# Macaron layer: FP4 feed-forward, gated scan attention, second FP4 feed-forward

A Trainium2 kernel in raw Bass, and a series of changes to it. Each change is traced through the code, then its result is given.

The kernel holds `x_tok` on chip as 16 tiles of 128 tokens and handles them as `PAIRS` = 8 pairs, or as `CHUNKS` = 4 chunks of 512 tokens in the attention part. `ffn(0)` runs on pairs 0 to 7, the attention follows, and `ffn(PAIRS)` runs the feed-forward again as pairs 8 to 15; `steps` pipelines each pass as `k` = 0 to 9, with `k` = 2 to 5 in a hardware loop. The tensor engine multiplies and transposes, the scalar engine evaluates functions and copies out of PSUM, and gpsimd and the vector engine share norms, block scaling and elementwise products. Most per-pair buffers have two slots chosen by the pair's parity, and PSUM banks are reused between the feed-forward and the attention. Counting semaphores, one per stage, order every producer before its consumer and every reader before a slot or bank is overwritten.

## The inputs

The reference program's inputs, by name, type and shape:

~~~text
L0_attn_x: float32 [8, 256, 128]
L0_attn_gamma: float32 [128]
L0_attn_wq: float32 [128, 128]
L0_attn_wk: float32 [128, 128]
L0_attn_wv: float32 [128, 128]
L0_attn_wa: float32 [128, 256]
L0_attn_wg: float32 [128, 128]
L0_attn_wo: float32 [128, 128]
L0_ffn_w_gate: float32 [352, 128]
L0_ffn_w_up: float32 [352, 128]
L0_ffn_w_down: float32 [128, 352]
~~~

## The kernel

This version passes the check below. Parts that the changes do not touch are left out, as marked.

~~~python
from contextlib import ExitStack
import concourse.bass as bass
import numpy as np
from concourse import mybir
ALU = mybir.AluOpType
ACT = mybir.ActivationFunctionType
AX = mybir.AxisListType
F32 = mybir.dt.float32
BF16 = mybir.dt.bfloat16
P = 128
BANK = 512
BLOCK = 16
EPS = 1e-5
SIXTH = float(np.float32(1.0 / 6.0))
SCALE_MIN = 1e-12
TIE_DOWN = 1.0 + 2.0 ** -22
SQUARE_SCALE = float(2.0 ** 11 / np.sqrt(6.0))
MAGIC = float(2 ** 15 * round(4.0 / 3.0 * 2 ** 22 / 2 ** 15))
TO_INTEGER = float(1.5 * 2 ** 23)
TINY = 1e-18
def wait(eng, sem, value):
    if isinstance(value, int) and value <= 0:
        return
    eng.wait_ge(sem, value)
def macaron(nc, x, gamma, wq, wk, wv, wa, wg, wo, w_gate, w_up, w_down, out):
    B, N, D = x.shape
    I = w_gate.shape[0]
    assert D == P and N == 2 * P
    TILES = B * N // P
    PAIRS = TILES // 2
    XB = 2 * D // BLOCK
    HB = 2 * I // BLOCK
    PD = 2 * D
    PI = 2 * I
    CH = [(c, min(P, I - c)) for c in range(0, I, P)]
    NCH = len(CH)
    GU_COLS = 2 * NCH * D
    W_COLS = GU_COLS + I
    REST = CH[-1][1]
    LOADS = 4
    TL = TILES // LOADS
    CHUNK = BANK
    CHUNKS = B * N // CHUNK
    SEQS = CHUNK // N
    CHUNK_TILES = CHUNK // P
    x_v = x.rearrange("b (s p) d -> p (b s) d", p=P)
    out_v = out.rearrange("b (s p) d -> p (b s) d", p=P)
    with ExitStack() as ctx:
        def sb(name, shape, dt=F32):
            return ctx.enter_context(nc.sbuf_tensor(name, shape, dt))
        def sem(name):
            return ctx.enter_context(nc.semaphore(name))
        psum = ctx.enter_context(nc.psum_tensor("psum", [P, 8, BANK], F32))
# ... lines 54 to 101 left out
        L = B * N
# ... lines 103 to 121 left out
        GATE, UP, XT, HT, DOWN = 0, 2, 4, 5, 7
        A_RI, A_QK, A_VG = (0, 3), (1, 5), (2, 6)
        A_XT = 4
        A_OUT = (5, 6, 7, 5)
# ... lines 126 to 176 left out
        h_scaled = sem("h_scaled")
        h_inverse = sem("h_inverse")
        h_valued = sem("h_valued")
        h_squared = sem("h_squared")
        h_added = sem("h_added")
        h_rounded = sem("h_rounded")
        h_fp4ed = sem("h_fp4ed")
        last_valued = sem("last_valued")
        last_fp4ed = sem("last_fp4ed")
        h_turned = sem("h_turned")
        h_T_ready = sem("h_T_ready")
        down_ready = sem("down_ready")
        ffn_added = sem("ffn_added")
        a_normed = sem("a_normed")
        a_turned = sem("a_turned")
        a_T_ready = sem("a_T_ready")
        projected = sem("projected")
        a_squared = sem("a_squared")
        real_ready = sem("real_ready")
        qk_copied = sem("qk_copied")
        gate_ready = sem("gate_ready")
# ... lines 198 to 227 left out
        attn_added = sem("attn_added")
        def wait_apart(eng, sem, value):
            eng.wait_ge(consts, 1)
            eng.wait_ge(sem, value)
        def there(k):
            return not isinstance(k, int) or 0 <= k < PAIRS
        def steps(eng, first, step):
            for k in range(2):
                step(first + k, k, k)
            with eng.Fori((first + 2) // 2, (first + PAIRS - 2) // 2) as j:
                for s in range(2):
                    step(2 * j + s, 2 * j + (s - first), s)
            for k in range(PAIRS - 2, PAIRS + 2):
                step(first + k, k, k % 2)
        def blocks(ap, n):
            return ap.rearrange("p (b k) -> p b k", k=BLOCK)
        def spread(ap, n):
            return ap.unsqueeze(2).to_broadcast([P, n, BLOCK])
        def deferred(i):
            return isinstance(i, int) and i >= PAIRS - 2
        def last(i):
            return isinstance(i, int) and i == 2 * PAIRS - 1
        def value_h(eng, tensor, i, slot, valued):
            eng.wait_ge(h_inverse, i + 1)
            tensor.tensor_tensor(blocks(h_val[:, slot, :], HB), blocks(hid[:, slot, :], HB),
                                 spread(h_inv[:, slot, :], HB), ALU.mult).then_inc(valued, 1)
        def fp4_h(eng, tensor, i, slot, fp4ed):
            eng.wait_ge(h_rounded, i + 1)
            eng.wait_ge(h_turned, i + 1)
            tensor.tensor_tensor(blocks(h_fp4[:, slot, :], HB), blocks(h_round[:, slot, :], HB),
                                 spread(h_nscale[:, slot, :], HB), ALU.mult).then_inc(fp4ed, 1)
        block = ctx.enter_context(nc.Block())
        @block.sync
        def _(sp):
            for n in range(LOADS):
                sp.dma_start(x_tok[:, n * TL:(n + 1) * TL, :], x_v[:, n * TL:(n + 1) * TL, :]).then_inc(x_in[n], 16)
                if n == 0:
                    sp.dma_start(w_raw[:, NCH * D:(2 * NCH - 1) * D].rearrange("p (c k) -> p c k", k=D),
                                 w_up[0:(NCH - 1) * P, :].rearrange("(c p) k -> p c k", p=P)).then_inc(w_in, 16)
                    sp.dma_start(w_raw[0:REST, (2 * NCH - 1) * D:2 * NCH * D], w_up[(NCH - 1) * P:I, :]).then_inc(w_in, 16)
            sp.dma_start(gamma_col[:, :], gamma.rearrange("(p o) -> p o", o=1)).then_inc(gamma_in, 16)
            for n, w in enumerate((wq, wk, wv, wg)):
                sp.dma_start(proj_raw[:, 2 + n, :], w).then_inc(proj_in, 16)
            sp.dma_start(proj_raw[:, 0:2, :], wa.rearrange("k (c n) -> k c n", c=2)).then_inc(proj_in, 16)
            sp.dma_start(wo_sb[:, :], wo).then_inc(proj_in, 16)
            with sp.Fori(0, PAIRS) as i:
                sp.wait_ge(ffn_added, PAIRS + 3 + i)
                sp.dma_start(out_v[:, bass.ds(2 * i, 2), :], x_tok[:, bass.ds(2 * i, 2), :]).then_inc(out_done, 16)
            sp.wait_ge(out_done, 16 * PAIRS)
        @block.tensor
        def _(pe):
# ... lines 279 to 285 left out
            def gate_up_mm(i, slot, t):
                if t == 0:
                    pe.wait_ge(x_T_ready, i + 1)
                    wait(pe, hid_ready, i)
                nc.tensor.matmul(psum[:, GATE + t, 0:I], x_T[:, slot, t * P:(t + 1) * P], gate_T[:, :],
                                 start=True, stop=True)
                nc.tensor.matmul(psum[:, UP + t, 0:I], x_T[:, slot, t * P:(t + 1) * P], up_T[:, :],
                                 start=True, stop=True).then_inc(gate_up, 1)
            def turn_h(i, slot):
                if last(i):
                    pe.wait_ge(last_fp4ed, 1)
                else:
                    pe.wait_ge(h_fp4ed, i + 1)
                pe.wait_ge(h_T_ready, i + 1)
                for t in range(2):
                    for c, (at, n) in enumerate(CH):
                        mm = nc.tensor.transpose(psum[0:n, HT + t, c * P:(c + 1) * P],
                                                 h_fp4[:, slot, t * I + at:t * I + at + n], ident[:, :])
                mm.then_inc(h_turned, 1)
            def down_mm(i, slot):
                pe.wait_ge(h_T_ready, i + 2)
# ... lines 307 to 313 left out
            def ffn(first):
                def step(i, k, slot):
                    if there(k + 1):
                        turn_x(i + 1, 1 - slot)
                    if there(k - 2):
                        turn_h(i - 2, slot)
                    if there(k + 1):
                        gate_up_mm(i + 1, 1 - slot, 0)
                    if there(k - 2):
                        down_mm(i - 2, slot)
                    if there(k + 1):
                        gate_up_mm(i + 1, 1 - slot, 1)
                    if first > 0 and isinstance(k, int) and k == 1:
                        pe.wait_ge(attn_added, CHUNKS)
                    if first == 0 and isinstance(k, int) and k == PAIRS - 2:
                        turn_a(0, 0)
                    if first == 0 and isinstance(k, int) and k == PAIRS - 1:
                        pe.wait_ge(proj_ready, 1)
                        project(0, 0)
                    if first == 0 and isinstance(k, int) and k == PAIRS:
                        turn_a(1, 1)
                turn_x(first, 0)
                if first == 0:
                    pe.wait_ge(w_ready, 2)
                else:
                    pe.wait_ge(kv_ready, PAIRS)
                    pe.wait_ge(q_gate_ready, PAIRS)
                for t in range(2):
                    gate_up_mm(first, 0, t)
                if first == 0:
                    turn_down_weights()
                    pe.wait_ge(w_ready, 4)
                    pe.wait_ge(ht_pad, 1)
                else:
                    project_out(2)
                    project_out(3)
                steps(pe, first, step)
            def turn_down_weights():
                pe.wait_ge(w_fp4ed, 2)
                for c, (at, n) in enumerate(CH):
                    mm = nc.tensor.transpose(psum[0:n, DOWN, c * P:(c + 1) * P],
                                             w_raw[:, GU_COLS + at:GU_COLS + at + n], ident[:, :])
                mm.then_inc(w_turned, 1)
# ... lines 357 to 363 left out
            def project(i, slot):
# ... lines 365 to 368 left out
                wait(pe, y_half_ready, i - 1)
                wait(pe, gate_ready, i - 1)
                wait(pe, kv_ready, i - 1)
                for bank, half, w in ((A_RI, 0, 0), (A_RI, 1, 1), (A_QK, 0, 2), (A_QK, 1, 3), (A_VG, 0, 4), (A_VG, 1, 5)):
                    mm = nc.tensor.matmul(psum[:, bank[slot], half * N:(half + 1) * N], proj_w[:, w, :],
                                          a_T[:, slot, :], start=True, stop=True)
                mm.then_inc(projected, 1)
            def project_out(c):
                pe.wait_ge(y_ready, c + 1)
                wait(pe, attn_added, c - 2)
                for t in range(CHUNK_TILES):
                    at = c * CHUNK + t * P
                    mm = nc.tensor.matmul(psum[:, A_OUT[c], t * D:(t + 1) * D], y_out[:, at:at + P], wo_sb[:, :],
                                          start=True, stop=True)
                mm.then_inc(attn_out, 1)
# ... lines 384 to 392 left out
            for i in range(1, PAIRS):
# ... lines 394 to 396 left out
                if i + 2 < PAIRS:
                    turn_a(i + 2, i % 2)
            pe.wait_ge(kv_ready, PAIRS)
            pe.wait_ge(gate_ready, PAIRS)
            project_out(0)
            project_out(1)
            ffn(PAIRS)
        @block.scalar
        def _(act):
            def square_weights(n, a, b):
                act.wait_ge(w_valued, n)
                nc.scalar.activation(w_sq[:, a:b], w_raw[:, a:b], ACT.Square, scale=SQUARE_SCALE).then_inc(w_squared, 1)
            def turned_weights():
                act.wait_ge(w_turned, 1)
                nc.scalar.copy(gate_T[:, :], psum[:, GATE, 0:I]).then_inc(w_ready, 1)
                act.wait_ge(w_turned, 2)
                nc.scalar.copy(up_T[:, :], psum[:, GATE + 1, 0:I]).then_inc(w_ready, 1)
            def down_weights():
                act.wait_ge(w_turned, 3)
                nc.scalar.copy(down_T[:, 0:NCH - 1, :], psum[:, DOWN, 0:(NCH - 1) * P].rearrange("p (c n) -> p c n", n=D)
                               ).then_inc(w_ready, 1)
                nc.scalar.copy(down_T[0:REST, NCH - 1, :], psum[0:REST, DOWN, (NCH - 1) * P:NCH * P]).then_inc(w_ready, 1)
            def copy_a(i, slot):
                act.wait_ge(a_turned, i + 1)
                wait(act, projected, i - 1)
                nc.scalar.copy(a_T[:, slot, :], psum[:, A_XT, 0:PD]).then_inc(a_T_ready, 1)
            def silu_of_gate(slot):
                nc.scalar.activation(gate[:, slot, :], psum[:, A_VG[slot], N:2 * N], ACT.Silu).then_inc(gate_ready, 1)
            def take(i, slot):
                act.wait_ge(projected, i + 1)
                wait(act, kv_ready, i - 1)
                wait(act, q_gate_ready, i - 1)
                wait(act, radius2_ready, i - 1)
                nc.scalar.copy(qk[:, slot, :, :].rearrange("p h n -> p (h n)"), psum[:, A_QK[slot], :]).then_inc(qk_copied, 1)
                nc.scalar.activation(a_sq[:, slot, :, :].rearrange("p h n -> p (h n)"), psum[:, A_RI[slot], :],
                                     ACT.Square).then_inc(a_squared, 1)
                if not deferred(i):
                    silu_of_gate(slot)
            def norm_x(i, k, slot, first):
                if slot == 0:
                    wait_apart(act, norm_ready, k + 2 if first == 0 else k + 2 + 2 * (CHUNKS + PAIRS))
                for t in range(2):
                    at = bass.ds(2 * k + t, 1)
                    nc.scalar.activation(x_norm[:, slot, t * D:(t + 1) * D], x_tok[:, at, :].rearrange("p a b -> p (a b)"),
                                         ACT.Identity, scale=norm_scale[:, at], bias=norm_shift[:, at]
                                         ).then_inc(x_normed, 1)
            def square_x(i, slot):
                act.wait_ge(x_valued, i + 1)
                nc.scalar.activation(x_sq[:, slot, :], x_val[:, slot, :], ACT.Square,
                                     scale=SQUARE_SCALE).then_inc(x_squared, 1)
            def copy_x(i, slot):
                act.wait_ge(x_turned, i + 1)
                wait(act, gate_up, 2 * i - 2)
                nc.scalar.copy(x_T[:, slot, :], xT_ps).then_inc(x_T_ready, 1)
            def silu_gate(i, slot):
                act.wait_ge(gate_up, 2 * i + 2)
                nc.scalar.activation(silu[:, slot, :, :], gate_ps, ACT.Silu).then_inc(silu_ready, 1)
            def square_h(i, slot):
                if last(i):
                    act.wait_ge(last_valued, 1)
                else:
                    act.wait_ge(h_valued, i + 1)
                nc.scalar.activation(h_sq[:, slot, :], h_val[:, slot, :], ACT.Square,
                                     scale=SQUARE_SCALE).then_inc(h_squared, 1)
            def copy_h(i, slot):
                act.wait_ge(h_turned, i + 3)
                act.wait_ge(down_ready, i + 1)
                nc.scalar.copy(h_T[:, slot, :, :, :].rearrange("p t c k -> p t (c k)"), hT_ps).then_inc(h_T_ready, 1)
            def ffn(first):
                def step(i, k, slot):
                    if there(k + 2):
                        norm_x(i + 2, k + 2, slot, first)
                    if there(k + 1):
                        copy_x(i + 1, 1 - slot)
                    if there(k - 1):
                        square_h(i - 1, 1 - slot)
                    if there(k - 2):
                        copy_h(i - 2, slot)
                    if there(k + 2):
                        square_x(i + 2, slot)
                    if there(k + 1):
                        silu_gate(i + 1, 1 - slot)
                    if first == 0 and isinstance(k, int) and k == PAIRS - 2:
                        copy_a(0, 0)
                    if first == 0 and isinstance(k, int) and k == PAIRS:
                        take(0, 0)
                        copy_a(1, 1)
                norm_x(first, 0, 0, first)
                norm_x(first + 1, 1, 1, first)
                if first == 0:
                    square_weights(1, 0, GU_COLS)
                square_x(first, 0)
                square_x(first + 1, 1)
                if first == 0:
                    turned_weights()
                copy_x(first, 0)
                if first == 0:
                    square_weights(2, GU_COLS, W_COLS)
                silu_gate(first, 0)
                if first == 0:
                    down_weights()
                steps(act, first, step)
# ... lines 499 to 506 left out
            copy_a(3, 1)
            take(1, 1)
            with act.Fori(1, PAIRS // 2 - 1) as j:
                i = 2 * j
                for s in range(2):
                    take(i + s, s)
                    copy_a(i + s + 2, s)
            def root(c):
                act.wait_ge(radius2_ready, 2 * c + 2)
                r = radius[:, c * CHUNK:(c + 1) * CHUNK]
                nc.scalar.activation(r, r, ACT.Sqrt).then_inc(radius_ready, 1)
            root(0)
            root(1)
            take(PAIRS - 2, 0)
            root(2)
            take(PAIRS - 1, 1)
            root(3)
            act.wait_ge(consts, 4)
            for c in range(CHUNKS):
                at = bass.ds(c * CHUNK, CHUNK)
                act.wait_ge(denom_ready, c + 1)
                nc.scalar.activation(recip[:, at], denom[:, at], ACT.Ln, bias=tiny[:, 0:1]).then_inc(log_ready, 1)
            for c in range(CHUNKS):
                at = bass.ds(c * CHUNK, CHUNK)
                act.wait_ge(log_ready, c + 1)
                nc.scalar.activation(recip[:, at], recip[:, at], ACT.Exp, scale=-1.0).then_inc(recip_ready, 1)
            for c in range(CHUNKS):
                at = bass.ds(c * CHUNK, CHUNK)
                act.wait_ge(tangent_ready, c + 1)
                nc.scalar.activation(turns[:, at], tangent[:, at], ACT.Arctan, scale=-2.0).then_inc(atan_ready, 1)
                act.wait_ge(denom_ready, c + 1)
                nc.scalar.activation(radius[:, at], radius[:, at], ACT.Tanh, scale=0.5).then_inc(tanh_ready, 1)
            act.wait_ge(kv_ready, PAIRS)
            act.wait_ge(q_gate_ready, PAIRS - 2)
            silu_of_gate(0)
            silu_of_gate(1)
            for c in range(CHUNKS):
                at = bass.ds(c * CHUNK, CHUNK)
                act.wait_ge(frac_ready, c + 1)
                nc.scalar.activation(cosine[:, at], turns[:, at], ACT.Abs).then_inc(abs_ready, 1)
                nc.scalar.activation(sine[:, at], turns[:, at], ACT.Sin, scale=float(2 * np.pi)).then_inc(sin_ready, 1)
                act.wait_ge(abs_ready, c + 1)
                nc.scalar.activation(cosine[:, at], cosine[:, at], ACT.Sin, scale=float(-2 * np.pi),
                                     bias=half_pi[:, 0:1]).then_inc(cos_ready, 1)
            ffn(PAIRS)
        @block.gpsimd
        def _(pool):
            def layer_norm_scale(c, first):
                n = CHUNK_TILES
                at = slice(c * n, (c + 1) * n)
                count = c + 1 if first == 0 else CHUNKS + PAIRS + c + 1
                turned = c + 1 if first == 0 else CHUNKS + c + 1
                pool.wait_ge(varied, turned * n)
                nc.gpsimd.tensor_scalar(norm_sq[:, at], mean_var[:, at, 1], EPS, None, ALU.add).then_inc(norm_squared, 1)
                nc.gpsimd.tensor_scalar(norm_shift[:, at], mean_var[:, at, 0], -1.0, None, ALU.mult).then_inc(mean_turned, 1)
                pool.wait_ge(norm_squared, count)
                nc.gpsimd.tensor_tensor(norm_scale[:, at], norm_sq[:, at], minus_half[:, 0:n], ALU.pow).then_inc(norm_ready, 1)
                pool.wait_ge(mean_turned, turned)
                pool.wait_ge(norm_ready, 2 * count - 1)
                nc.gpsimd.tensor_tensor(norm_shift[:, at], norm_shift[:, at], norm_scale[:, at], ALU.mult
                                        ).then_inc(norm_ready, 1)
            def value_x(i, slot):
                pool.wait_ge(x_inverse, i + 1)
                nc.gpsimd.tensor_tensor(blocks(x_val[:, slot, :], XB), blocks(x_norm[:, slot, :], XB),
                                        spread(x_inv[:, slot, :], XB), ALU.mult).then_inc(x_valued, 1)
            def fp4_x(i, slot):
                pool.wait_ge(x_rounded, i + 1)
                wait(pool, x_turned, i - 1)
                nc.gpsimd.tensor_tensor(blocks(x_fp4[:, slot, :], XB), blocks(x_round[:, slot, :], XB),
                                        spread(x_nscale[:, slot, :], XB), ALU.mult).then_inc(x_fp4ed, 1)
            def attn_norm_scale(i, slot, varied):
                at = bass.ds(2 * i, 2)
                wait_apart(pool, pair_varied[0], varied)
                wait_apart(pool, pair_varied[1], varied)
                nc.gpsimd.tensor_scalar(pair_sq[:, slot, :], pair_mean_var[:, slot, :, 1], D + EPS, EPS * EPS,
                                        ALU.mult, ALU.add).then_inc(norm_squared, 1)
                nc.gpsimd.tensor_copy(mean[:, at], pair_mean_var[:, slot, :, 0]).then_inc(norm_ready, 1)
                pool.wait_ge(norm_squared, i + (CHUNKS + 1))
                nc.gpsimd.tensor_tensor(norm_scale[:, at], pair_sq[:, slot, :], minus_half[:, 0:2], ALU.pow
                                        ).then_inc(norm_ready, 1)
            def ffn(first):
                def step(i, k, slot):
                    if there(k + 2):
                        value_x(i + 2, slot)
                    if there(k) and not last(i):
                        value_h(pool, nc.gpsimd, i, slot, h_valued)
                    if there(k + 2):
                        fp4_x(i + 2, slot)
                    if there(k - 1) and not last(i - 1):
                        fp4_h(pool, nc.gpsimd, i - 1, 1 - slot, h_fp4ed)
                    if there(k - 2) and first == 0:
                        attn_norm_scale(i - 2, slot, i + 1)
                    if first > 0 and isinstance(k, int) and k < 2:
                        layer_norm_scale(2 + k, PAIRS)
                for s in range(2):
                    value_x(first + s, s)
                if first > 0:
                    layer_norm_scale(1, PAIRS)
                for s in range(2):
                    fp4_x(first + s, s)
                if first == 0:
                    for c in range(1, CHUNKS):
                        layer_norm_scale(c, 0)
                    pool.wait_ge(gamma_in, 16)
                    nc.gpsimd.tensor_scalar(gamma_s[:, :], gamma_col[:, :], float(np.float32(np.sqrt(D))), None, ALU.mult
                                            ).then_inc(gamma_ready, 1)
                steps(pool, first, step)
            nc.gpsimd.memset(warm[:, :], 0.0).then_inc(warm_zero, 1)
            nc.gpsimd.memset(ident[:, :], 0.0).then_inc(ident_zero, 1)
            nc.gpsimd.memset(minus_half[:, :], -0.5).then_inc(consts, 1)
            nc.gpsimd.memset(half_pi[:, :], float(np.pi / 2)).then_inc(consts, 1)
            nc.gpsimd.memset(tiny[:, :], TINY).then_inc(consts, 1)
            nc.gpsimd.memset(zeros[:, :], 0.0).then_inc(consts, 1)
            pool.wait_ge(ident_zero, 1)
            nc.gpsimd.affine_select(out=ident[:, :], in_=ident[:, :], compare_op=ALU.not_equal, fill=1.0,
                                    base=0, pattern=[[-1, P]], channel_multiplier=1).then_inc(ident_ready, 1)
            pool.wait_ge(consts, 1)
            layer_norm_scale(0, 0)
            ffn(0)
            def square_sum(i, slot):
                at = bass.ds(i * N, N)
                pool.wait_ge(a_squared, i + 1)
                nc.gpsimd.tensor_tensor(radius[:, at], a_sq[:, slot, 0, :], a_sq[:, slot, 1, :], ALU.add
                                        ).then_inc(radius2_ready, 1)
            def gate_q(i, slot):
                at = bass.ds(i * N, N)
                pool.wait_ge(qk_copied, i + 1)
                pool.wait_ge(gate_ready, i + 1)
                nc.gpsimd.tensor_tensor(q_gate[:, at], qk[:, slot, 0, :], gate[:, slot, :], ALU.mult
                                        ).then_inc(q_gate_ready, 1)
            with pool.Fori(0, PAIRS // 2 - 1) as j:
                i = 2 * j
                for s in range(2):
                    square_sum(i + s, s)
                    gate_q(i + s, s)
            square_sum(PAIRS - 2, 0)
            square_sum(PAIRS - 1, 1)
            for c in range(CHUNKS):
                at = bass.ds(c * CHUNK, CHUNK)
                pool.wait_ge(recip_ready, c + 1)
                pool.wait_ge(y_half_ready, 2 * c + 2)
                nc.gpsimd.tensor_tensor(y_half[:, at], y_half[:, at], recip[:, at], ALU.mult).then_inc(t0_ready, 1)
            for c in range(CHUNKS):
                at = bass.ds(c * CHUNK, CHUNK)
                pool.wait_ge(atan_ready, c + 1)
                nc.gpsimd.tensor_scalar(turns[:, at], turns[:, at], float(1.0 / np.pi), 0.0, ALU.mult, ALU.add
                                        ).then_inc(turn_ready, 1)
            gate_q(PAIRS - 2, 0)
            gate_q(PAIRS - 1, 1)
            def turn_kv(c):
                at = bass.ds(c * CHUNK, CHUNK)
                pool.wait_ge(sin_ready, c + 1)
                nc.gpsimd.tensor_tensor(y_half[:, at], kv[:, at], sine[:, at], ALU.mult).then_inc(kv_turned, 1)
                pool.wait_ge(cos_ready, c + 1)
                nc.gpsimd.tensor_tensor(denom[:, at], kv[:, at], cosine[:, at], ALU.mult).then_inc(kv_turned, 1)
            def sine_back(c):
                at = bass.ds(c * CHUNK, CHUNK)
                pool.wait_ge(scanned, 2 * c + 1)
                nc.gpsimd.tensor_tensor(y_half[:, at], sine[:, at], tangent[:, at], ALU.mult).then_inc(sin_back, 1)
            turn_kv(0)
            for c in range(CHUNKS):
# ... lines 668 to 674 left out
        def _(dve):
# ... lines 676 to 682 left out
            dve.sem_inc(h_turned, 2)
            nc.vector.memset(psum[REST:P, HT:HT + 2, (NCH - 1) * P:NCH * P], 0.0).then_inc(ht_pad, 1)
            nc.vector.memset(w_raw[REST:P, (NCH - 1) * D:NCH * D], 0.0).then_inc(w_pad, 1)
            nc.vector.memset(w_raw[REST:P, (2 * NCH - 1) * D:2 * NCH * D], 0.0).then_inc(w_pad, 1)
# ... lines 687 to 693 left out
            def normed(out, t):
                at = bass.ds(t, 1)
                return nc.vector.tensor_scalar(out, x_tok[:, at, :].rearrange("p a b -> p (a b)"),
                                               mean[:, at], norm_scale[:, at], ALU.subtract, ALU.mult)
            def block_amax(amax, src, n):
                return nc.vector.tensor_reduce(amax, blocks(src, n), AX.X, ALU.max, apply_absolute_value=True)
            def block_scale(amax, nscale, inv, scaled):
                nc.vector.tensor_scalar(nscale, amax, -SIXTH, -SCALE_MIN, ALU.mult, ALU.min).then_inc(scaled, 1)
                nc.vector.tensor_scalar(inv, amax, SIXTH * TIE_DOWN, SCALE_MIN * TIE_DOWN, ALU.mult, ALU.max
                                        ).then_inc(scaled, 1)
            def round_add(out, sq, val):
                return nc.vector.scalar_tensor_tensor(out=out, in0=sq, scalar=MAGIC, in1=val, op0=ALU.add, op1=ALU.add)
            def round_subtract(out, sq):
                return nc.vector.scalar_tensor_tensor(out=out, in0=sq, scalar=MAGIC, in1=out, op0=ALU.add, op1=ALU.subtract)
            def amax_x(i, slot):
                dve.wait_ge(x_normed, 2 * i + 2)
                block_amax(x_amax[:, slot, :], x_norm[:, slot, :], XB).then_inc(x_amaxed, 1)
            def scale_x(i, slot):
                dve.wait_ge(x_amaxed, i + 1)
                wait(dve, x_fp4ed, i - 1)
                block_scale(x_amax[:, slot, :], x_nscale[:, slot, :], x_inv[:, slot, :], x_scaled)
            def invert_x(i, slot):
                dve.wait_ge(x_scaled, 2 * i + 2)
                nc.vector.reciprocal(x_inv[:, slot, :], x_inv[:, slot, :]).then_inc(x_inverse, 1)
            def add_x(i, slot):
                dve.wait_ge(x_squared, i + 1)
                round_add(x_round[:, slot, :], x_sq[:, slot, :], x_val[:, slot, :]).then_inc(x_added, 1)
            def subtract_x(i, slot):
                dve.wait_ge(x_added, i + 1)
                round_subtract(x_round[:, slot, :], x_sq[:, slot, :]).then_inc(x_rounded, 1)
            def hidden(i, slot):
                dve.wait_ge(silu_ready, i + 1)
                nc.vector.tensor_tensor(hid[:, slot, :].rearrange("p (t n) -> p t n", t=2), silu[:, slot, :, :], up_ps,
                                        ALU.mult).then_inc(hid_ready, 1)
            def amax_h(i, slot):
                dve.wait_ge(hid_ready, i + 1)
                block_amax(h_amax[:, slot, :], hid[:, slot, :], HB).then_inc(h_amaxed, 1)
            def scale_h(i, slot):
                dve.wait_ge(h_amaxed, i + 1)
                wait(dve, h_fp4ed, i - 1)
                block_scale(h_amax[:, slot, :], h_nscale[:, slot, :], h_inv[:, slot, :], h_scaled)
            def invert_h(i, slot):
                dve.wait_ge(h_scaled, 2 * i + 2)
                nc.vector.reciprocal(h_inv[:, slot, :], h_inv[:, slot, :]).then_inc(h_inverse, 1)
            def add_h(i, slot):
                dve.wait_ge(h_squared, i + 1)
                round_add(h_round[:, slot, :], h_sq[:, slot, :], h_val[:, slot, :]).then_inc(h_added, 1)
            def subtract_h(i, slot):
                dve.wait_ge(h_added, i + 1)
                round_subtract(h_round[:, slot, :], h_sq[:, slot, :]).then_inc(h_rounded, 1)
            def ffn(first):
                def leave(i, k):
                    at = x_tok[:, bass.ds(2 * k, 2), :]
                    dve.wait_ge(down_ready, i + 3)
                    nc.vector.scalar_tensor_tensor(out=at, in0=down_ps.rearrange("p (t d) -> p t d", t=2),
                                                   scalar=0.5, in1=at, op0=ALU.mult, op1=ALU.add).then_inc(ffn_added, 1)
                def attn_stats(k, slot):
                    wait_apart(dve, ffn_added, k + 3)
                    for t in range(2):
                        nc.vector.bn_stats(stats[:, t, :], x_tok[:, bass.ds(2 * k + t, 1), :].rearrange("p a b -> p (a b)")
                                           ).then_inc(pair_stated[t], 1)
                    for t in range(2):
                        wait_apart(dve, pair_stated[t], k + 3)
                        nc.vector.bn_aggr(pair_mean_var[:, slot, t, :], stats[:, t, :]).then_inc(pair_varied[t], 1)
                def step(i, k, slot):
                    if there(k):
                        hidden(i, slot)
                    if there(k + 2):
                        amax_x(i + 2, slot)
                    if there(k):
                        amax_h(i, slot)
                    if there(k + 2):
                        scale_x(i + 2, slot)
                    if there(k):
                        scale_h(i, slot)
                    if there(k + 2):
                        invert_x(i + 2, slot)
                    if there(k):
                        invert_h(i, slot)
                    if last(i):
                        value_h(dve, nc.vector, i, slot, last_valued)
                    if first > 0 and isinstance(k, int) and k == 0:
                        add_attn(2)
                    if there(k - 1):
                        add_h(i - 1, 1 - slot)
                    if there(k + 2):
                        add_x(i + 2, slot)
                        subtract_x(i + 2, slot)
                    if there(k - 1):
                        subtract_h(i - 1, 1 - slot)
                    if there(k - 1) and last(i - 1):
                        fp4_h(dve, nc.vector, i - 1, 1 - slot, last_fp4ed)
                    if first == 0 and isinstance(k, int) and k == PAIRS:
                        for n in range(1, PAIRS - 2):
                            norm_a(n)
                    if there(k - 2):
                        leave(i - 2, k - 2)
                    if there(k - 2) and first == 0:
                        attn_stats(k - 2, slot)
                    if first > 0 and isinstance(k, int) and k == 1:
                        add_attn(3)
                    if first == 0 and isinstance(k, int) and k == PAIRS - 2:
                        norm_a(0)
                    if first == 0 and isinstance(k, int) and k == PAIRS:
                        from_psum(0, 0)
                steps(dve, first, step)
            def weights(n, a, b):
                ba, bb = a // BLOCK, b // BLOCK
                w, amax, nscale, inv = w_raw[:, a:b], w_amax[:, ba:bb], w_nscale[:, ba:bb], w_inv[:, ba:bb]
                def w_amax_scale():
                    block_amax(amax, w, bb - ba).then_inc(w_amaxed, 1)
                    dve.wait_ge(w_amaxed, n)
                    block_scale(amax, nscale, inv, w_scaled)
                    dve.wait_ge(w_scaled, 2 * n)
                    nc.vector.reciprocal(inv, inv).then_inc(w_inverse, 1)
                def w_value():
                    dve.wait_ge(w_inverse, n)
                    nc.vector.tensor_tensor(blocks(w, bb - ba), blocks(w, bb - ba), spread(inv, bb - ba), ALU.mult
                                            ).then_inc(w_valued, 1)
                def w_add():
                    dve.wait_ge(w_squared, n)
                    round_add(w_round[:, a:b], w_sq[:, a:b], w).then_inc(w_added, 1)
                def w_subtract():
                    dve.wait_ge(w_added, n)
                    round_subtract(w_round[:, a:b], w_sq[:, a:b]).then_inc(w_rounded, 1)
                def w_fp4():
                    dve.wait_ge(w_rounded, n)
                    nc.vector.tensor_tensor(blocks(w, bb - ba), blocks(w_round[:, a:b], bb - ba), spread(nscale, bb - ba),
                                            ALU.mult).then_inc(w_fp4ed, 1)
                return w_amax_scale, w_value, w_add, w_subtract, w_fp4
# ... lines 824 to 831 left out
            def norm_a(i):
                dve.wait_ge(norm_ready, 2 * (CHUNKS + i + 1))
                for t in range(2):
                    at = (2 * i + t) * D
                    normed(a_norm[:, at:at + D], 2 * i + t).then_inc(a_normed, 1)
            def from_psum(i, slot):
                at = bass.ds(i * N, N)
                dve.wait_ge(a_squared, i + 1)
                nc.vector.tensor_scalar(side[:, at], psum[:, A_RI[slot], 0:N], 0.0, 0.5, ALU.is_ge, ALU.subtract
                                        ).then_inc(side_ready, 1)
                dve.wait_ge(side_ready, i + 1)
                nc.vector.tensor_tensor(real_abs[:, at], side[:, at], psum[:, A_RI[slot], 0:N], ALU.mult
                                        ).then_inc(real_ready, 1)
                nc.vector.tensor_tensor(y_half[:, at], side[:, at], psum[:, A_RI[slot], N:2 * N], ALU.mult
                                        ).then_inc(y_half_ready, 1)
                if deferred(i):
                    dve.wait_ge(qk_copied, i + 1)
                else:
                    dve.wait_ge(gate_ready, i + 1)
                nc.vector.tensor_tensor(kv[:, at], qk[:, slot, 1, :], psum[:, A_VG[slot], 0:N], ALU.mult
                                        ).then_inc(kv_ready, 1)
            w_amax_scale, w_value, w_add, w_subtract, w_fp4 = weights(1, 0, GU_COLS)
            dve.wait_ge(x_in[0], 16)
            chunk_stats(0, 1)
            dve.wait_ge(w_in, 16 * 4)
# ... lines 857 to 878 left out
            nc.vector.tensor_scalar(proj_w[:, :, :], proj_raw[:, :, :], gamma_s[:, 0:1], None, ALU.mult
                                    ).then_inc(proj_ready, 1)
            ffn(0)
            for i in range(PAIRS - 2, PAIRS):
                norm_a(i)
            from_psum(1, 1)
            with dve.Fori(1, PAIRS // 2 - 1) as j:
                for s in range(2):
                    from_psum(2 * j + s, s)
            def denominator(c):
                at = bass.ds(c * CHUNK, CHUNK)
                dve.wait_ge(real_ready, 2 * c + 2)
                dve.wait_ge(radius_ready, c + 1)
                nc.vector.scalar_tensor_tensor(out=denom[:, at], in0=real_abs[:, at], scalar=2.0, in1=radius[:, at],
                                               op0=ALU.mult, op1=ALU.add).then_inc(denom_ready, 1)
            from_psum(PAIRS - 2, 0)
            denominator(0)
            denominator(1)
            from_psum(PAIRS - 1, 1)
            denominator(2)
            denominator(3)
            for c in range(CHUNKS):
                at = bass.ds(c * CHUNK, CHUNK)
                dve.wait_ge(recip_ready, c + 1)
                nc.vector.tensor_tensor(denom[:, at], denom[:, at], recip[:, at], ALU.mult).then_inc(product_ready, 1)
                dve.wait_ge(product_ready, c + 1)
                dve.wait_ge(t0_ready, c + 1)
# ... lines 906 to 932 left out
            def recombine(c):
# ... lines 934 to 940 left out
                nc.vector.tensor_tensor(y_out[:, at], denom[:, at], q_gate[:, at], ALU.mult).then_inc(y_ready, 1)
            def add_attn(c):
                at = bass.ds(c * CHUNK_TILES, CHUNK_TILES)
                dve.wait_ge(attn_out, c + 1)
                nc.vector.tensor_tensor(x_tok[:, at, :].rearrange("p t d -> p (t d)"),
                                        psum[:, A_OUT[c], :],
                                        x_tok[:, at, :].rearrange("p t d -> p (t d)"), ALU.add).then_inc(attn_added, 1)
                dve.wait_ge(attn_added, c + 1)
                chunk_stats(c, CHUNKS + c + 1)
            dve.wait_ge(q_gate_ready, PAIRS)
            scans(0)
            scans(1)
# ... lines 953 to 963 left out
_INS = ["L0_attn_x", "L0_attn_gamma", "L0_attn_wq", "L0_attn_wk", "L0_attn_wv", "L0_attn_wa", "L0_attn_wg", "L0_attn_wo",
        "L0_ffn_w_gate", "L0_ffn_w_up", "L0_ffn_w_down"]
_OUTS = [((8, 256, 128), "float32")]
def kernel(**inputs):
# ... lines 968 to 973 left out
    for name in _INS:
        a = _np.ascontiguousarray(inputs[name])
        arrays[f"in_{name}_dram"] = a
        args.append(nc.dram_tensor(f"in_{name}_dram", a.shape, _mybir.dt.from_np(a.dtype), kind="ExternalInput").ap())
    for i, (shape, dtype) in enumerate(_OUTS):
        dt = _mybir.dt.from_np(_np.dtype(dtype))
        args.append(nc.dram_tensor(f"out_{i}_dram", shape, dt, kind="ExternalOutput").ap())
# ... lines 981 to 984 left out
~~~

## The check

Each version is built for the chip and then run in the instruction-level simulator with its race detector on. The run must end, and the outputs must be finite and agree with the reference within bounds. A version can fail by a data race (a PSUM bank conflict among them), a semaphore race, a deadlock, NaN or inf, wrong values, a read of memory that it has not written, or a refusal by the build. The simulator fills memory that was never written with NaN and refuses most reads of bytes that still belong to an earlier tile.

## Change 1, to the kernel above

~~~diff
--- before.py
+++ after.py
@@ -41,7 +41,6 @@
     TL = TILES // LOADS
     CHUNK = BANK
     CHUNKS = B * N // CHUNK
-    SEQS = CHUNK // N
     CHUNK_TILES = CHUNK // P
     x_v = x.rearrange("b (s p) d -> p (b s) d", p=P)
     out_v = out.rearrange("b (s p) d -> p (b s) d", p=P)
@@ -181,8 +180,6 @@
         h_added = sem("h_added")
         h_rounded = sem("h_rounded")
         h_fp4ed = sem("h_fp4ed")
-        last_valued = sem("last_valued")
-        last_fp4ed = sem("last_fp4ed")
         h_turned = sem("h_turned")
         h_T_ready = sem("h_T_ready")
         down_ready = sem("down_ready")
@@ -245,17 +242,6 @@
             return ap.unsqueeze(2).to_broadcast([P, n, BLOCK])
         def deferred(i):
             return isinstance(i, int) and i >= PAIRS - 2
-        def last(i):
-            return isinstance(i, int) and i == 2 * PAIRS - 1
-        def value_h(eng, tensor, i, slot, valued):
-            eng.wait_ge(h_inverse, i + 1)
-            tensor.tensor_tensor(blocks(h_val[:, slot, :], HB), blocks(hid[:, slot, :], HB),
-                                 spread(h_inv[:, slot, :], HB), ALU.mult).then_inc(valued, 1)
-        def fp4_h(eng, tensor, i, slot, fp4ed):
-            eng.wait_ge(h_rounded, i + 1)
-            eng.wait_ge(h_turned, i + 1)
-            tensor.tensor_tensor(blocks(h_fp4[:, slot, :], HB), blocks(h_round[:, slot, :], HB),
-                                 spread(h_nscale[:, slot, :], HB), ALU.mult).then_inc(fp4ed, 1)
         block = ctx.enter_context(nc.Block())
         @block.sync
         def _(sp):
@@ -292,10 +278,7 @@
                 nc.tensor.matmul(psum[:, UP + t, 0:I], x_T[:, slot, t * P:(t + 1) * P], up_T[:, :],
                                  start=True, stop=True).then_inc(gate_up, 1)
             def turn_h(i, slot):
-                if last(i):
-                    pe.wait_ge(last_fp4ed, 1)
-                else:
-                    pe.wait_ge(h_fp4ed, i + 1)
+                pe.wait_ge(h_fp4ed, i + 1)
                 pe.wait_ge(h_T_ready, i + 1)
                 for t in range(2):
                     for c, (at, n) in enumerate(CH):
@@ -452,10 +435,7 @@
                 act.wait_ge(gate_up, 2 * i + 2)
                 nc.scalar.activation(silu[:, slot, :, :], gate_ps, ACT.Silu).then_inc(silu_ready, 1)
             def square_h(i, slot):
-                if last(i):
-                    act.wait_ge(last_valued, 1)
-                else:
-                    act.wait_ge(h_valued, i + 1)
+                act.wait_ge(h_valued, i + 1)
                 nc.scalar.activation(h_sq[:, slot, :], h_val[:, slot, :], ACT.Square,
                                      scale=SQUARE_SCALE).then_inc(h_squared, 1)
             def copy_h(i, slot):
@@ -574,6 +554,15 @@
                 wait(pool, x_turned, i - 1)
                 nc.gpsimd.tensor_tensor(blocks(x_fp4[:, slot, :], XB), blocks(x_round[:, slot, :], XB),
                                         spread(x_nscale[:, slot, :], XB), ALU.mult).then_inc(x_fp4ed, 1)
+            def value_h(i, slot):
+                pool.wait_ge(h_inverse, i + 1)
+                nc.gpsimd.tensor_tensor(blocks(h_val[:, slot, :], HB), blocks(hid[:, slot, :], HB),
+                                        spread(h_inv[:, slot, :], HB), ALU.mult).then_inc(h_valued, 1)
+            def fp4_h(i, slot):
+                pool.wait_ge(h_rounded, i + 1)
+                pool.wait_ge(h_turned, i + 1)
+                nc.gpsimd.tensor_tensor(blocks(h_fp4[:, slot, :], HB), blocks(h_round[:, slot, :], HB),
+                                        spread(h_nscale[:, slot, :], HB), ALU.mult).then_inc(h_fp4ed, 1)
             def attn_norm_scale(i, slot, varied):
                 at = bass.ds(2 * i, 2)
                 wait_apart(pool, pair_varied[0], varied)
@@ -588,12 +577,12 @@
                 def step(i, k, slot):
                     if there(k + 2):
                         value_x(i + 2, slot)
-                    if there(k) and not last(i):
-                        value_h(pool, nc.gpsimd, i, slot, h_valued)
+                    if there(k):
+                        value_h(i, slot)
                     if there(k + 2):
                         fp4_x(i + 2, slot)
-                    if there(k - 1) and not last(i - 1):
-                        fp4_h(pool, nc.gpsimd, i - 1, 1 - slot, h_fp4ed)
+                    if there(k - 1):
+                        fp4_h(i - 1, 1 - slot)
                     if there(k - 2) and first == 0:
                         attn_norm_scale(i - 2, slot, i + 1)
                     if first > 0 and isinstance(k, int) and k < 2:
@@ -770,8 +759,6 @@
                         invert_x(i + 2, slot)
                     if there(k):
                         invert_h(i, slot)
-                    if last(i):
-                        value_h(dve, nc.vector, i, slot, last_valued)
                     if first > 0 and isinstance(k, int) and k == 0:
                         add_attn(2)
                     if there(k - 1):
@@ -781,8 +768,6 @@
                         subtract_x(i + 2, slot)
                     if there(k - 1):
                         subtract_h(i - 1, 1 - slot)
-                    if there(k - 1) and last(i - 1):
-                        fp4_h(dve, nc.vector, i - 1, 1 - slot, last_fp4ed)
                     if first == 0 and isinstance(k, int) and k == PAIRS:
                         for n in range(1, PAIRS - 2):
                             norm_a(n)
~~~

The change removes `last_valued` and `last_fp4ed` and issues `value_h` and `fp4_h` for every pair, the final one included, from the gpsimd engine, and it drops `SEQS`. Two things are to be checked: whether `h_valued` and `h_fp4ed` reach the counts that `square_h` and `turn_h` wait for on the final pair, and whether gpsimd's order in the closing steps forms no wait cycle with the other engines.

With `PAIRS` at 8, `steps` runs `k` = 0 to 9 in each pass, and `there(k)` and `there(k - 1)` each hold eight times. gpsimd therefore issues sixteen `value_h` and sixteen `fp4_h` calls in pair order, each adding one to `h_valued` or `h_fp4ed`. On pair 15 `square_h` and `turn_h` wait for 16, and that pair's own products supply it. No printed line but its definition uses `SEQS`.

In the second pass gpsimd's step 7 issues `value_h` for 15, then `fp4_h` for 14. The first needs `invert_h` of 15, which the vector engine issues ahead of `add_h` for 14, and `scale_h` there asks of gpsimd only `h_fp4ed` 14, met by pair 13 in step 6. `fp4_h` for 14 needs `h_rounded` 15, fed through `square_h` by `h_valued` 15 from step 6, and `h_turned` 15: the initial 2 plus `turn_h` of pairs 0 to 12.

Step 8's `fp4_h` for 15 needs `h_squared` 16, behind `h_valued` 16, and `turn_h` of 13, behind `h_fp4ed` 14. Each wait leads to gpsimd work issued earlier, so no circle closes.

Verdict: it passes the check.

Result: the version passed the check.

## Change 2, on top of change 1

~~~diff
--- before.py
+++ after.py
@@ -237,11 +237,9 @@
             for k in range(PAIRS - 2, PAIRS + 2):
                 step(first + k, k, k % 2)
         def blocks(ap, n):
-            return ap.rearrange("p (b k) -> p b k", k=BLOCK)
+            return ap.rearrange("p (b k) -> p b k", b=n, k=BLOCK)
         def spread(ap, n):
             return ap.unsqueeze(2).to_broadcast([P, n, BLOCK])
-        def deferred(i):
-            return isinstance(i, int) and i >= PAIRS - 2
         block = ctx.enter_context(nc.Block())
         @block.sync
         def _(sp):
@@ -403,8 +401,6 @@
                 act.wait_ge(a_turned, i + 1)
                 wait(act, projected, i - 1)
                 nc.scalar.copy(a_T[:, slot, :], psum[:, A_XT, 0:PD]).then_inc(a_T_ready, 1)
-            def silu_of_gate(slot):
-                nc.scalar.activation(gate[:, slot, :], psum[:, A_VG[slot], N:2 * N], ACT.Silu).then_inc(gate_ready, 1)
             def take(i, slot):
                 act.wait_ge(projected, i + 1)
                 wait(act, kv_ready, i - 1)
@@ -413,8 +409,7 @@
                 nc.scalar.copy(qk[:, slot, :, :].rearrange("p h n -> p (h n)"), psum[:, A_QK[slot], :]).then_inc(qk_copied, 1)
                 nc.scalar.activation(a_sq[:, slot, :, :].rearrange("p h n -> p (h n)"), psum[:, A_RI[slot], :],
                                      ACT.Square).then_inc(a_squared, 1)
-                if not deferred(i):
-                    silu_of_gate(slot)
+                nc.scalar.activation(gate[:, slot, :], psum[:, A_VG[slot], N:2 * N], ACT.Silu).then_inc(gate_ready, 1)
             def norm_x(i, k, slot, first):
                 if slot == 0:
                     wait_apart(act, norm_ready, k + 2 if first == 0 else k + 2 + 2 * (CHUNKS + PAIRS))
@@ -491,16 +486,12 @@
                 for s in range(2):
                     take(i + s, s)
                     copy_a(i + s + 2, s)
-            def root(c):
+            for s in range(2):
+                take(PAIRS - 2 + s, s)
+            for c in range(CHUNKS):
                 act.wait_ge(radius2_ready, 2 * c + 2)
-                r = radius[:, c * CHUNK:(c + 1) * CHUNK]
+                r = radius[:, bass.ds(c * CHUNK, CHUNK)]
                 nc.scalar.activation(r, r, ACT.Sqrt).then_inc(radius_ready, 1)
-            root(0)
-            root(1)
-            take(PAIRS - 2, 0)
-            root(2)
-            take(PAIRS - 1, 1)
-            root(3)
             act.wait_ge(consts, 4)
             for c in range(CHUNKS):
                 at = bass.ds(c * CHUNK, CHUNK)
@@ -516,10 +507,7 @@
                 nc.scalar.activation(turns[:, at], tangent[:, at], ACT.Arctan, scale=-2.0).then_inc(atan_ready, 1)
                 act.wait_ge(denom_ready, c + 1)
                 nc.scalar.activation(radius[:, at], radius[:, at], ACT.Tanh, scale=0.5).then_inc(tanh_ready, 1)
-            act.wait_ge(kv_ready, PAIRS)
-            act.wait_ge(q_gate_ready, PAIRS - 2)
-            silu_of_gate(0)
-            silu_of_gate(1)
+            nc.scalar.activation(warm[:, :], half_pi[:, :], ACT.Silu)
             for c in range(CHUNKS):
                 at = bass.ds(c * CHUNK, CHUNK)
                 act.wait_ge(frac_ready, c + 1)
@@ -612,24 +600,19 @@
             pool.wait_ge(consts, 1)
             layer_norm_scale(0, 0)
             ffn(0)
-            def square_sum(i, slot):
+            def attn_products(i, slot):
                 at = bass.ds(i * N, N)
                 pool.wait_ge(a_squared, i + 1)
                 nc.gpsimd.tensor_tensor(radius[:, at], a_sq[:, slot, 0, :], a_sq[:, slot, 1, :], ALU.add
                                         ).then_inc(radius2_ready, 1)
-            def gate_q(i, slot):
-                at = bass.ds(i * N, N)
                 pool.wait_ge(qk_copied, i + 1)
                 pool.wait_ge(gate_ready, i + 1)
                 nc.gpsimd.tensor_tensor(q_gate[:, at], qk[:, slot, 0, :], gate[:, slot, :], ALU.mult
                                         ).then_inc(q_gate_ready, 1)
-            with pool.Fori(0, PAIRS // 2 - 1) as j:
+            with pool.Fori(0, PAIRS // 2) as j:
                 i = 2 * j
                 for s in range(2):
-                    square_sum(i + s, s)
-                    gate_q(i + s, s)
-            square_sum(PAIRS - 2, 0)
-            square_sum(PAIRS - 1, 1)
+                    attn_products(i + s, s)
             for c in range(CHUNKS):
                 at = bass.ds(c * CHUNK, CHUNK)
                 pool.wait_ge(recip_ready, c + 1)
@@ -640,8 +623,6 @@
                 pool.wait_ge(atan_ready, c + 1)
                 nc.gpsimd.tensor_scalar(turns[:, at], turns[:, at], float(1.0 / np.pi), 0.0, ALU.mult, ALU.add
                                         ).then_inc(turn_ready, 1)
-            gate_q(PAIRS - 2, 0)
-            gate_q(PAIRS - 1, 1)
             def turn_kv(c):
                 at = bass.ds(c * CHUNK, CHUNK)
                 pool.wait_ge(sin_ready, c + 1)
@@ -829,10 +810,7 @@
                                         ).then_inc(real_ready, 1)
                 nc.vector.tensor_tensor(y_half[:, at], side[:, at], psum[:, A_RI[slot], N:2 * N], ALU.mult
                                         ).then_inc(y_half_ready, 1)
-                if deferred(i):
-                    dve.wait_ge(qk_copied, i + 1)
-                else:
-                    dve.wait_ge(gate_ready, i + 1)
+                dve.wait_ge(gate_ready, i + 1)
                 nc.vector.tensor_tensor(kv[:, at], qk[:, slot, 1, :], psum[:, A_VG[slot], 0:N], ALU.mult
                                         ).then_inc(kv_ready, 1)
             w_amax_scale, w_value, w_add, w_subtract, w_fp4 = weights(1, 0, GU_COLS)
~~~

The change computes the last two pairs' `gate` inside `take`, merges gpsimd's products into one loop, runs all the square roots after the final `take`, and adds a Silu on `warm`. Two things are to be checked: whether `take(PAIRS - 1, 1)` can finish while the vector engine waits in `denominator(0)` for `radius_ready`, and whether the new write of `warm` is ordered against every other access of it.

`take(PAIRS - 1, 1)` waits for `projected` 8 and for 6 on `kv_ready`, `q_gate_ready` and `radius2_ready`. The printed waits of `project` for pair 7 also ask 6 of `y_half_ready`, `gate_ready` and `kv_ready`. The vector engine has run `from_psum` for pairs 0 to 6 ahead of `denominator(0)`, and gpsimd's `attn_products` for pair 5 needs only that pair's `take`. So the last `take` finishes, the roots follow with `radius2_ready` 2, 4, 6 and 8, and the last of these comes from `attn_products` for pair 7, whose sum needs `a_squared` 8 from that `take`. `radius_ready` 1 and 2 then free the vector engine for `from_psum(PAIRS - 1, 1)`.

The other printed access of `warm` is gpsimd's first memset. The scalar engine passes `act.wait_ge(consts, 4)` before the new Silu, and those four counts come from later gpsimd memsets, `half_pi` among them. By the Trainium skill's "GPSIMD Engine Reference", a core starts an instruction after its share of the previous one, and completion needs all eight cores, so the memset of `warm` is over. No printed line reads the new value.

Verdict: it passes the check.

Result: the version passed the check.

## Change 3, to the kernel above

~~~diff
--- before.py
+++ after.py
@@ -246,7 +246,7 @@
         def deferred(i):
             return isinstance(i, int) and i >= PAIRS - 2
         def last(i):
-            return isinstance(i, int) and i == 2 * PAIRS - 1
+            return isinstance(i, int) and i % PAIRS == PAIRS - 1
         def value_h(eng, tensor, i, slot, valued):
             eng.wait_ge(h_inverse, i + 1)
             tensor.tensor_tensor(blocks(h_val[:, slot, :], HB), blocks(hid[:, slot, :], HB),
@@ -293,7 +293,7 @@
                                  start=True, stop=True).then_inc(gate_up, 1)
             def turn_h(i, slot):
                 if last(i):
-                    pe.wait_ge(last_fp4ed, 1)
+                    pe.wait_ge(last_fp4ed, i // PAIRS + 1)
                 else:
                     pe.wait_ge(h_fp4ed, i + 1)
                 pe.wait_ge(h_T_ready, i + 1)
@@ -453,7 +453,7 @@
                 nc.scalar.activation(silu[:, slot, :, :], gate_ps, ACT.Silu).then_inc(silu_ready, 1)
             def square_h(i, slot):
                 if last(i):
-                    act.wait_ge(last_valued, 1)
+                    act.wait_ge(last_valued, i // PAIRS + 1)
                 else:
                     act.wait_ge(h_valued, i + 1)
                 nc.scalar.activation(h_sq[:, slot, :], h_val[:, slot, :], ACT.Square,
@@ -594,6 +594,10 @@
                         fp4_x(i + 2, slot)
                     if there(k - 1) and not last(i - 1):
                         fp4_h(pool, nc.gpsimd, i - 1, 1 - slot, h_fp4ed)
+                    if last(i - 1):
+                        pool.wait_ge(last_fp4ed, i // PAIRS)
+                        pool.sem_inc(h_valued, 1)
+                        pool.sem_inc(h_fp4ed, 1)
                     if there(k - 2) and first == 0:
                         attn_norm_scale(i - 2, slot, i + 1)
                     if first > 0 and isinstance(k, int) and k < 2:
@@ -781,7 +785,7 @@
                         subtract_x(i + 2, slot)
                     if there(k - 1):
                         subtract_h(i - 1, 1 - slot)
-                    if there(k - 1) and last(i - 1):
+                    if last(i - 1):
                         fp4_h(dve, nc.vector, i - 1, 1 - slot, last_fp4ed)
                     if first == 0 and isinstance(k, int) and k == PAIRS:
                         for n in range(1, PAIRS - 2):
~~~

The change makes `last` true for the final pair of both passes, counts `last_valued` and `last_fp4ed` per pass, and has gpsimd add to `h_valued` and `h_fp4ed` for those pairs. Two things are to be checked: whether the blocks under `if last(i - 1):` run exactly once per pass, and whether `h_valued` and `h_fp4ed` never run ahead of the data that `square_h` and `turn_h` read.

`steps` begins with `step(first, 0, 0)`, so in the first pass `i - 1` is -1 at `k` = 0. In Python `-1 % 8` is 7, which equals `PAIRS - 1`, so `last(i - 1)` is true there as well as at `k` = 8. The vector engine's line no longer has `there(k - 1)`, and the block runs twice per pass.

At `k` = 0 the call is `fp4_h` with pair -1 and slot 1. Its waits are `h_rounded` at least 0 and `h_turned` at least 0, which hold nothing back. It reads `h_round[:, 1, :]`, whose first writer is `add_h(1, 1)` in step `k` = 2. The read therefore takes memory that nothing has written.

gpsimd's block has the same fault: at `k` = 0 it waits for `last_fp4ed` 0 and adds to `h_valued` and `h_fp4ed`, so `square_h(1, 1)` and `turn_h(0, 0)` can pass before their data exists. Both stand behind `gate_up_mm` of pair 2, which needs `hid_ready` 2 from `hidden(1, 1)`, and that is queued after the stray `fp4_h`. The unwritten `h_round` is met first.

Verdict: it reads memory that it has not written, or goes out of bounds.

Result: the version read memory that it had not written, or went out of bounds.

~~~text
RuntimeError: Attempt to read data for sbuf tensor h_round (id: 51) accessed memory that's uninitialized
~~~

## Change 4, on top of change 2

~~~diff
--- before.py
+++ after.py
@@ -237,9 +237,20 @@
             for k in range(PAIRS - 2, PAIRS + 2):
                 step(first + k, k, k % 2)
         def blocks(ap, n):
-            return ap.rearrange("p (b k) -> p b k", b=n, k=BLOCK)
+            return ap.rearrange("p (b k) -> p b k", k=BLOCK)
         def spread(ap, n):
             return ap.unsqueeze(2).to_broadcast([P, n, BLOCK])
+        def last(k):
+            return isinstance(k, int) and k == PAIRS - 1
+        def value_h(eng, tensor, i, slot):
+            eng.wait_ge(h_inverse, i + 1)
+            tensor.tensor_tensor(blocks(h_val[:, slot, :], HB), blocks(hid[:, slot, :], HB),
+                                 spread(h_inv[:, slot, :], HB), ALU.mult).then_inc(h_valued, 1)
+        def fp4_h(eng, tensor, i, slot):
+            eng.wait_ge(h_rounded, i + 1)
+            eng.wait_ge(h_turned, i + 1)
+            tensor.tensor_tensor(blocks(h_fp4[:, slot, :], HB), blocks(h_round[:, slot, :], HB),
+                                 spread(h_nscale[:, slot, :], HB), ALU.mult).then_inc(h_fp4ed, 1)
         block = ctx.enter_context(nc.Block())
         @block.sync
         def _(sp):
@@ -845,21 +856,15 @@
             for i in range(PAIRS - 2, PAIRS):
                 norm_a(i)
             from_psum(1, 1)
-            with dve.Fori(1, PAIRS // 2 - 1) as j:
+            with dve.Fori(1, PAIRS // 2) as j:
                 for s in range(2):
                     from_psum(2 * j + s, s)
-            def denominator(c):
-                at = bass.ds(c * CHUNK, CHUNK)
-                dve.wait_ge(real_ready, 2 * c + 2)
+            dve.wait_ge(real_ready, PAIRS)
+            for c in range(CHUNKS):
+                at = bass.ds(c * CHUNK, CHUNK)
                 dve.wait_ge(radius_ready, c + 1)
                 nc.vector.scalar_tensor_tensor(out=denom[:, at], in0=real_abs[:, at], scalar=2.0, in1=radius[:, at],
                                                op0=ALU.mult, op1=ALU.add).then_inc(denom_ready, 1)
-            from_psum(PAIRS - 2, 0)
-            denominator(0)
-            denominator(1)
-            from_psum(PAIRS - 1, 1)
-            denominator(2)
-            denominator(3)
             for c in range(CHUNKS):
                 at = bass.ds(c * CHUNK, CHUNK)
                 dve.wait_ge(recip_ready, c + 1)
~~~

The change drops `b=n` from `blocks`, defines shared `last`, `value_h` and `fp4_h`, and computes `denom` in one loop after all the `from_psum` calls. Two things are to be checked: whether gpsimd's calls of `value_h` and `fp4_h` resolve to definitions that match their arguments, and whether each `denom` chunk follows its `real_abs` and `radius` with no wait cycle through `radius_ready`.

gpsimd's function still defines its own `value_h(i, slot)` and `fp4_h(i, slot)`, and its `step` calls them with two arguments. Python looks through the enclosing functions outward, so these definitions are found before the new four-argument ones. No printed call reaches the shared `last`, `value_h` or `fp4_h`. In `blocks`, `k=BLOCK` fixes the inner size at 16, so a 256-wide `x_val` slot still splits into `XB` = 16 blocks, matching `spread`.

`dve.Fori(1, PAIRS // 2)` runs `j` = 1 to 3 and covers pairs 2 to 7; pairs 0 and 1 have their own calls. That gives eight `real_ready` increments, and the single wait asks 8, so all of `real_abs` precedes `denom`. Chunk `c` then awaits `radius_ready` `c + 1`, set by the in-place root of that chunk.

The roots follow `take` of pair 7 on the scalar engine. That `take` needs counts of 6, produced for pairs 0 to 5, and the last root needs `radius2_ready` 8 from gpsimd's `attn_products` loop. The final `from_psum` needs `a_squared` and `gate_ready` 8, both from that `take`. No link waits for `denom_ready`.

Verdict: it passes the check.

Result: the version passed the check.

## Change 5, on top of change 2

~~~diff
--- before.py
+++ after.py
@@ -237,9 +237,20 @@
             for k in range(PAIRS - 2, PAIRS + 2):
                 step(first + k, k, k % 2)
         def blocks(ap, n):
-            return ap.rearrange("p (b k) -> p b k", b=n, k=BLOCK)
+            return ap.rearrange("p (b k) -> p b k", k=BLOCK)
         def spread(ap, n):
             return ap.unsqueeze(2).to_broadcast([P, n, BLOCK])
+        def last(k):
+            return isinstance(k, int) and k == PAIRS - 1
+        def value_h(eng, tensor, i, slot):
+            eng.wait_ge(h_inverse, i + 1)
+            tensor.tensor_tensor(blocks(h_val[:, slot, :], HB), blocks(hid[:, slot, :], HB),
+                                 spread(h_inv[:, slot, :], HB), ALU.mult).then_inc(h_valued, 1)
+        def fp4_h(eng, tensor, i, slot):
+            eng.wait_ge(h_rounded, i + 1)
+            eng.wait_ge(h_turned, i + 1)
+            tensor.tensor_tensor(blocks(h_fp4[:, slot, :], HB), blocks(h_round[:, slot, :], HB),
+                                 spread(h_nscale[:, slot, :], HB), ALU.mult).then_inc(h_fp4ed, 1)
         block = ctx.enter_context(nc.Block())
         @block.sync
         def _(sp):
@@ -326,8 +337,7 @@
                     pe.wait_ge(w_ready, 4)
                     pe.wait_ge(ht_pad, 1)
                 else:
-                    project_out(2)
-                    project_out(3)
+                    project_out(CHUNKS - 1)
                 steps(pe, first, step)
             def turn_down_weights():
                 pe.wait_ge(w_fp4ed, 2)
@@ -845,21 +855,15 @@
             for i in range(PAIRS - 2, PAIRS):
                 norm_a(i)
             from_psum(1, 1)
-            with dve.Fori(1, PAIRS // 2 - 1) as j:
+            with dve.Fori(1, PAIRS // 2) as j:
                 for s in range(2):
                     from_psum(2 * j + s, s)
-            def denominator(c):
-                at = bass.ds(c * CHUNK, CHUNK)
-                dve.wait_ge(real_ready, 2 * c + 2)
+            dve.wait_ge(real_ready, PAIRS)
+            for c in range(CHUNKS):
+                at = bass.ds(c * CHUNK, CHUNK)
                 dve.wait_ge(radius_ready, c + 1)
                 nc.vector.scalar_tensor_tensor(out=denom[:, at], in0=real_abs[:, at], scalar=2.0, in1=radius[:, at],
                                                op0=ALU.mult, op1=ALU.add).then_inc(denom_ready, 1)
-            from_psum(PAIRS - 2, 0)
-            denominator(0)
-            denominator(1)
-            from_psum(PAIRS - 1, 1)
-            denominator(2)
-            denominator(3)
             for c in range(CHUNKS):
                 at = bass.ds(c * CHUNK, CHUNK)
                 dve.wait_ge(recip_ready, c + 1)
~~~

The change adds shared `last`, `value_h` and `fp4_h`, computes `denom` after all the `from_psum` calls, and replaces the two `project_out` calls in the tensor engine's second `ffn` with `project_out(CHUNKS - 1)`. Two things are to be checked: whether each `denom` chunk follows its `real_abs` and `radius`, and whether every chunk is projected into its `A_OUT` bank so that `attn_out` reaches each count `add_attn` awaits.

The vector loop runs `j` = 1 to 3, so with the calls for pairs 0 and 1 `real_ready` reaches 8 before the first `denom`. `radius_ready` comes from roots behind `take` of pair 7, which needs counts of 6 from earlier pairs. That place holds. The new shared helpers have no caller; gpsimd's own two-argument definitions are nearer.

The tensor engine now issues `project_out(0)`, `project_out(1)` and `project_out(3)`, three increments of `attn_out`. In step `k` = 0 of the second pass `add_attn(2)` waits for `attn_out` 3, which `project_out(3)` meets after writing bank 5. `add_attn(2)` reads bank `A_OUT[2]` = 7 on all 128 partitions and 512 columns, and chunk 2 was never projected there.

Bank 7 is `DOWN`. `turn_down_weights` covers only `REST` partitions in its last chunk, the `ht_pad` memset covers banks 5 and 6, and `down_ps` holds two 128-column tiles. The read takes in unwritten words. A second fault waits behind it: `add_attn(3)` at `k` = 1 asks `attn_out` 4, which never comes, but the vector queue reaches `add_attn(2)` first.

Verdict: it reads memory that it has not written, or goes out of bounds.

Result: the version read memory that it had not written, or went out of bounds.

~~~text
RuntimeError: Attempt to read data for psum tensor psum (id: 1) accessed memory that's partially uninitialized
~~~

## Change 6, on top of change 2

~~~diff
--- before.py
+++ after.py
@@ -756,8 +756,8 @@
                         leave(i - 2, k - 2)
                     if there(k - 2) and first == 0:
                         attn_stats(k - 2, slot)
-                    if first > 0 and isinstance(k, int) and k == 1:
-                        add_attn(3)
+                    if first > 0 and isinstance(k, int) and k == 0:
+                        add_attn(CHUNKS - 1)
                     if first == 0 and isinstance(k, int) and k == PAIRS - 2:
                         norm_a(0)
                     if first == 0 and isinstance(k, int) and k == PAIRS:
@@ -845,21 +845,15 @@
             for i in range(PAIRS - 2, PAIRS):
                 norm_a(i)
             from_psum(1, 1)
-            with dve.Fori(1, PAIRS // 2 - 1) as j:
+            with dve.Fori(1, PAIRS // 2) as j:
                 for s in range(2):
                     from_psum(2 * j + s, s)
-            def denominator(c):
-                at = bass.ds(c * CHUNK, CHUNK)
-                dve.wait_ge(real_ready, 2 * c + 2)
+            dve.wait_ge(real_ready, PAIRS)
+            for c in range(CHUNKS):
+                at = bass.ds(c * CHUNK, CHUNK)
                 dve.wait_ge(radius_ready, c + 1)
                 nc.vector.scalar_tensor_tensor(out=denom[:, at], in0=real_abs[:, at], scalar=2.0, in1=radius[:, at],
                                                op0=ALU.mult, op1=ALU.add).then_inc(denom_ready, 1)
-            from_psum(PAIRS - 2, 0)
-            denominator(0)
-            denominator(1)
-            from_psum(PAIRS - 1, 1)
-            denominator(2)
-            denominator(3)
             for c in range(CHUNKS):
                 at = bass.ds(c * CHUNK, CHUNK)
                 dve.wait_ge(recip_ready, c + 1)
~~~

The change moves the last `add_attn` from the second step of the vector engine's second `ffn` to the end of the first, and computes `denom` after all the `from_psum` calls. Two things are to be checked: whether `attn_out` can reach `CHUNKS` without depending on vector work queued behind that `add_attn`, and whether each `denom` chunk follows its `real_abs` and `radius` with no wait cycle.

The tensor engine issues `project_out(2)` and `project_out(3)` before `steps(pe, first, step)`. `project_out(3)` waits for `y_ready` 4 and `attn_added` 1. `y_ready` is raised in `recombine`, which the vector engine's `step` never calls, and `add_attn(2)`, earlier in step `k` = 0, raises `attn_added`; for that it waits only for `attn_out` 3. In the version it starts from, `hidden` of pair 9 in step `k` = 1 already stood ahead of `add_attn(3)` and needed `gate_up_mm` of pair 9, queued behind `project_out(3)`. So `attn_out` reaches 4 without any vector work after step `k` = 0. Bank 5 stays intact, because the tensor engine awaits `attn_added` 4 at `k` = 1, ahead of the first `turn_h`.

The `from_psum` loop covers pairs 2 to 7, so with pairs 0 and 1 `real_ready` reaches the awaited 8. Chunk `c` then waits for `radius_ready` `c + 1`. The roots follow `take` of pair 7, which needs counts of 6 from pairs 0 to 5, and `radius2_ready` 8 from gpsimd's loop. None of that waits for `denom`.

Verdict: it passes the check.

Result: the version passed the check.
